# A change to a kernel

A Trainium2 kernel in raw Bass. Each change is traced through the code before it is run; then its result is given, and at the end why.

## The inputs

From the reference program:

~~~python
kernel_name = 'mk_sandwich_d1_jaxref_r8_1c8e9f'
_drawn_inputs = setup_inputs
def setup_inputs(seed: int=0):
    np.random.seed(seed)
    _w = jnp.asarray
    def _L0_attn_setup():
        import jax, jax.numpy as jnp
        import numpy as np
        import math
        D_MODEL = 256
        N_HEADS = 16
        D_HEAD = 128
        BATCH = 2
        SEQ = 256
        key = jax.random.key(seed)
        ks = jax.random.split(key, 5)
        std = 0.02
        x = jax.random.normal(ks[0], (BATCH, SEQ, D_MODEL), dtype=jnp.float32)
        W_Q = std * jax.random.normal(ks[1], (N_HEADS, D_HEAD, D_MODEL), dtype=jnp.float32)
        W_K = std * jax.random.normal(ks[2], (N_HEADS, D_HEAD, D_MODEL), dtype=jnp.float32)
        W_V = std * jax.random.normal(ks[3], (N_HEADS, D_HEAD, D_MODEL), dtype=jnp.float32)
        W_O = std * jax.random.normal(ks[4], (N_HEADS, D_MODEL, D_HEAD), dtype=jnp.float32)
        return {'x': x, 'W_Q': W_Q, 'W_K': W_K, 'W_V': W_V, 'W_O': W_O}
    _L0_attn_in = _L0_attn_setup()
    def _L0_ffn_setup():
        import jax, jax.numpy as jnp
        import numpy as np
        TOP_K = 8
        key = jax.random.key(seed)
        k1, k2, k3 = jax.random.split(key, 3)
        B, S, H, E = (4, 512, 256, 64)
        hidden_states = jax.random.normal(k1, (B, S, H), dtype=jnp.float32)
        router_weight = jax.random.normal(k2, (E, H), dtype=jnp.float32)
        router_bias = jnp.zeros((E,), dtype=jnp.float32)
        expert_bias = jax.random.normal(k3, (E, H), dtype=jnp.float32) * 0.1
        return {'hidden_states': hidden_states, 'router_weight': router_weight, 'router_bias': router_bias, 'expert_bias': expert_bias}
    _L0_ffn_in = _L0_ffn_setup()
    _d = {'L0_attn_x': _L0_attn_in['x'], 'L0_attn_W_Q': _L0_attn_in['W_Q'], 'L0_attn_W_K': _L0_attn_in['W_K'], 'L0_attn_W_V': _L0_attn_in['W_V'], 'L0_attn_W_O': _L0_attn_in['W_O'], 'L0_ffn_router_weight': _L0_ffn_in['router_weight'], 'L0_ffn_router_bias': _L0_ffn_in['router_bias'], 'L0_ffn_expert_bias': _L0_ffn_in['expert_bias']}
    _x0 = _d['L0_attn_x']
    _d['L0_attn_x'] = jax.random.normal(jax.random.fold_in(jax.random.key(seed), 1), (4, 256, 256), dtype=_x0.dtype)
    del _x0
    return _d
def setup_inputs(seed=0):
    import zlib
    import numpy as np
    out = dict(_drawn_inputs(seed))
    spreads = {'L0_ffn_router_bias': (0.0, 0.1)}
    factors = {}
    for name, (base, spread) in spreads.items():
        noise = np.random.default_rng([zlib.crc32(name.encode()), seed]).standard_normal(out[name].shape)
        drawn = base * np.exp(spread * noise) if base else spread * noise
        out[name] = jnp.asarray(drawn.astype(out[name].dtype))
    for name, factor in factors.items():
        out[name] = (out[name] * factor).astype(out[name].dtype)
    return out
~~~

## The kernel

This version passes the check below. Parts that the changes do not touch are left out, as marked.

~~~python
from contextlib import ExitStack
import concourse.bass as bass
from concourse import mybir
F32 = mybir.dt.float32
F16 = mybir.dt.float16
ALU = mybir.AluOpType
ACT = mybir.ActivationFunctionType
AX = mybir.AxisListType.X
P = 128
B, SEQ, D = 4, 256, 256
HEADS, DH = 16, 128
EXPERTS, TOP_K = 64, 8
KD = D // P
TILES = B * SEQ // P
UNITS = B * HEADS
ITER = 8
LAST = UNITS // ITER - 1
WCOLS = 3 * D + D
QW, KW, VW, OW = 0, D, 2 * D, 3 * D
STAGE = 8
EARLY = 4
EPS = 1e-5
NEG = -1.0e9
X_SCALE = 8.0
W_SCALE = 64.0
QKV_DOWN = 0.125
QKV_SCALE = X_SCALE * W_SCALE * QKV_DOWN
P_SCALE = 16384.0
Z_DOWN = 1.0 / 16384.0
A_SCALE = QKV_SCALE * W_SCALE
S_SCALE = float(DH) ** -0.5 / QKV_SCALE ** 2
MASK = NEG / S_SCALE
HUGE = 3.0e38
STRUCK = -3.0e38
def is_int(v):
    return isinstance(v, int)
def positive(count):
    return not is_int(count) or count > 0
def in_register(eng, count):
    return count if is_int(count) else eng.to_reg(count)
def layer_kernel(nc, x, weights, router_w, router_b, expert_b, out):
    x_dram = x.rearrange("(t p) d -> p t d", p=P)
    out_dram = out.rearrange("(t p) d -> p t d", p=P)
    with ExitStack() as ctx:
        def sb(name, shape, dt):
            return ctx.enter_context(nc.sbuf_tensor(name, shape, dt))
        def pb(name, cols=512):
            return ctx.enter_context(nc.psum_tensor(name, [P, cols], F32))
        def sem(name):
            return ctx.enter_context(nc.semaphore(name))
        x_sb = sb("x_sb", [P, TILES, D], F32)
# ... lines 52 to 70 left out
        attn = sb("attn", [P, TILES, D], F32)
# ... lines 72 to 81 left out
        norm_of = {}
        for who in ["x0", "x1"] + [f"{s}{lane}" for s in ("attn", "mid", "mix") for lane in lanes]:
# ... lines 84 to 88 left out
        x_mid = [sb(f"x_mid{i}", [P, D], F32) for i in lanes]
# ... lines 90 to 95 left out
        top = [sb(f"top{i}", [P, TOP_K], F32) for i in lanes]
        struck = [sb(f"struck{i}", [P, EXPERTS], F32) for i in lanes]
        chosen = [sb(f"chosen{i}", [P, P], F32) for i in lanes]
        top_sum = [sb(f"top_sum{i}", [P, 1], F32) for i in lanes]
        chosenT = [sb(f"chosenT{i}", [P, P], F32) for i in lanes]
        y_sb = [sb(f"y_sb{i}", [P, D], F32) for i in lanes]
# ... lines 102 to 159 left out
        stats_of = {s: sem(f"stats_{s}") for s in ("x", "attn", "mid", "mix")}
# ... lines 161 to 176 left out
        def all_units(eng, unit):
            for U in (-2, -1):
                unit(U // ITER, U % ITER)
            for t in (0, 1):
                for k in range(ITER):
                    unit(t, k)
            with eng.Fori(2, LAST) as t:
                for k in range(ITER):
                    unit(t, k)
            for k in range(ITER):
                unit(LAST, k)
            unit(LAST + 1, 0)
        def exists(t, k, ahead):
            return not is_int(t) or 0 <= ITER * t + k + ahead < UNITS
        def is_last(t):
            return is_int(t) and t == LAST
        def number(t, k, ahead=0):
            return t * ITER + (k + ahead)
        def pair_number(t, k):
            return t * (ITER // 2) + k // 2
        X_TILE_AT = {2 * i - 3: i for i in range(2, TILES)}
        def moments(dve, who, lane, src, count):
            bn6, mv, _, _ = norm_of[f"{who}{lane}"]
            nc.vector.bn_stats(bn6[:, :], src).then_inc(stats_of[who], 1)
            n = in_register(dve, count)
            dve.wait_ge(x_loaded[0], 16)
            dve.wait_ge(stats_of[who], n)
            nc.vector.bn_aggr(mv[:, :], bn6[:, :]).then_inc(moments_of[who], 1)
        def inverse_deviation(pool, who, lane, eps, scale, count):
            _, mv, var, rstd = norm_of[f"{who}{lane}"]
            n = in_register(pool, count)
            pool.wait_ge(consts_ready, 2)
            if who == "mix":
                pool.wait_ge(mix_eps_ready, n)
            pool.wait_ge(moments_of[who], n)
            nc.gpsimd.tensor_scalar(var[:, :], mv[:, 1:2], eps, scale, ALU.add, ALU.mult).then_inc(var_of[who], 1)
            pool.wait_ge(var_of[who], count)
            nc.gpsimd.tensor_tensor(rstd[:, :], var[:, :], minus_half[:, :], ALU.pow).then_inc(rstd_of[who], 1)
        def normalised(dve, who, lane, dst, src, count, done):
            _, mv, _, rstd = norm_of[f"{who}{lane}"]
            dve.wait_ge(rstd_of[who], count)
            nc.vector.tensor_scalar(dst, src, mv[:, 0:1], rstd[:, 0:1], ALU.subtract, ALU.mult).then_inc(done, 1)
        @block.sync
        def _(sp):
            sp.dma_start(x_sb[:, 0:2, :], x_dram[:, 0:2, :]).then_inc(x_loaded[0], 16)
            for h in range(HEADS):
                if h >= STAGE:
                    sp.wait_ge(qk_weights_split, h - STAGE + 1)
                    if h - STAGE < EARLY:
                        sp.wait_ge(vo_weights_split, h - STAGE + 1)
                    else:
                        sp.wait_ge(vo_weights_low, h - STAGE + 1 - EARLY)
                sp.dma_start(w_raw[:, h % STAGE, :], weights[h]).then_inc(w_loaded[h], 16)
                if 1 <= h < B:
                    sp.dma_start(x_sb[:, 2 * h:2 * h + 2, :], x_dram[:, 2 * h:2 * h + 2, :]).then_inc(x_loaded[h], 16)
                if h == B:
                    sp.dma_start(rw_sb[:, :, :], router_w).then_inc(small_loaded, 16)
                    sp.dma_start(rb_sb[:, :], router_b).then_inc(small_loaded, 16)
                    sp.dma_start(eb_sb[:, :], expert_b).then_inc(small_loaded, 16)
            with sp.Fori(0, TILES) as e:
                sp.wait_ge(out_ready, e + 1)
                sp.dma_start(out_dram[:, bass.ds(e, 1), :], out_sb[:, bass.ds(e, 1), :]).then_inc(out_stored, 16)
            sp.wait_ge(out_stored, 16 * TILES)
        @block.gpsimd
        def _(pool):
# ... lines 242 to 247 left out
            def token_rstd(i):
                inverse_deviation(pool, "x", i % 2, EPS, X_SCALE ** -2, i + 1)
# ... lines 250 to 255 left out
            nc.gpsimd.memset(averager[:, :], 1.0 / D).then_inc(consts_ready, 1)
            nc.gpsimd.memset(attn[:, :, :], 0.0).then_inc(attn_cleared, 1)
            for lane in lanes:
                nc.gpsimd.memset(chosen[lane][:, :], 0.0).then_inc(attn_cleared, 1)
            def finish(lane, e, step):
                if step == 0:
                    inverse_deviation(pool, "attn", lane, EPS * A_SCALE ** 2, 1.0, e + 1)
                if step == 1:
                    pool.wait_ge(attn_normed, e + 1)
                    nc.gpsimd.tensor_tensor(x_mid[lane][:, :], attn_n[lane][:, :], x_sb[:, e, :],
                                            ALU.add).then_inc(mid_ready, 1)
                if step == 2:
                    inverse_deviation(pool, "mid", lane, EPS, 1.0, e + 1)
                if step == 3:
                    inverse_deviation(pool, "mix", lane, mix_eps[lane][:, 0:1], 1.0, e + 1)
                if step == 5:
                    n = in_register(pool, e + 1)
                    pool.wait_ge(consts_ready, 2)
                    pool.wait_ge(expo_ready, n)
                    nc.gpsimd.tensor_scalar(mix_eps[lane][:, :], expo_sum[lane][:, :], expo_sum[lane][:, 0:1], EPS,
                                            ALU.mult, ALU.mult).then_inc(mix_eps_ready, 1)
                if step == 4:
                    _, mv, _, rstd = norm_of[f"mix{lane}"]
                    n = in_register(pool, e + 1)
                    pool.wait_ge(consts_ready, 2)
                    pool.wait_ge(rstd_of["mix"], n)
                    nc.gpsimd.tensor_scalar(mix_shift[:, :], mv[:, 0:1], rstd[:, 0:1], -1.0,
                                            ALU.mult, ALU.mult).then_inc(mix_shift_ready, 1)
                    n = in_register(pool, e + 1)
                    pool.wait_ge(consts_ready, 2)
                    pool.wait_ge(mix_shift_ready, n)
                    nc.gpsimd.tensor_scalar(y_n[lane][:, :], y_sb[lane][:, :], rstd[:, 0:1], mix_shift[:, 0:1],
                                            ALU.mult, ALU.add).then_inc(y_normed, 1)
                    pool.wait_ge(y_normed, e + 1)
                    nc.gpsimd.tensor_tensor(out_sb[:, e, :], y_n[lane][:, :], x_mid[lane][:, :],
                                            ALU.add).then_inc(out_ready, 1)
            def unit(t, k):
                U = number(t, k)
                if is_int(t) and EARLY <= U + 6 < HEADS:
                    h = U + 6
                    pool.wait_ge(w_loaded[h], 16)
                    nc.gpsimd.tensor_scalar(w_raw[:, h % STAGE, VW:WCOLS], w_raw[:, h % STAGE, VW:WCOLS], W_SCALE,
                                            1.0, ALU.mult, ALU.mult).then_inc(vo_weights_scaled, 1)
                    nc.gpsimd.tensor_scalar(w_hi[:, h, 0:VW], w_raw[:, h % STAGE, 0:VW], W_SCALE, 1.0,
                                            ALU.mult, ALU.mult).then_inc(w_hi_by_pool, 1)
                if exists(t, k, 1):
                    n = in_register(pool, U + 2)
                    pool.wait_ge(consts_ready, 2)
                    pool.wait_ge(sums_inverted, n)
                    s = (k + 1) % 2
                    nc.gpsimd.tensor_scalar(probs[:, s, 0:P], probs[:, s, 0:P], inv_sum[:, s, 0:1], P_SCALE,
                                            ALU.mult, ALU.mult)
                    nc.gpsimd.tensor_scalar(probs[:, s, P:3 * P], probs[:, s, P:3 * P], inv_sum[:, s, 1:2], P_SCALE,
                                            ALU.mult, ALU.mult).then_inc(probs_scaled, 1)
                if is_int(t) and EARLY <= U + 4 < HEADS:
                    h = U + 4
                    pool.wait_ge(vo_weights_high, h + 1 - EARLY)
                    nc.gpsimd.tensor_tensor(w_lo[:, h, VW:WCOLS], w_raw[:, h % STAGE, VW:WCOLS],
                                            w_hi[:, h, VW:WCOLS], ALU.subtract).then_inc(vo_weights_low, 1)
                if is_int(t) and U in X_TILE_AT:
                    token_rstd(X_TILE_AT[U])
                if not is_int(t) or 2 <= t <= LAST:
                    for at, step in ((1, 0), (1, 1), (2, 2), (6, 5)) + (() if is_last(t) else ((7, 3), (7, 4))):
                        if k == at:
                            finish(0, t - 2, step)
            all_units(pool, unit)
            finish(0, TILES - 3, 3)
            finish(1, TILES - 2, 0)
            finish(2, TILES - 1, 0)
            finish(1, TILES - 2, 2)
            finish(2, TILES - 1, 2)
            finish(0, TILES - 3, 4)
            for step in (5, 3):
                for lane in (1, 2):
                    finish(lane, TILES - 3 + lane, step)
        @block.scalar
        def _(act):
            def weights_high(h, first, end):
                act.wait_ge(w_loaded[h], 16)
                nc.scalar.activation(w_hi[:, h, first:end], w_raw[:, h, first:end], ACT.Copy,
                                     scale=W_SCALE).then_inc(w_hi_by_act, 1)
            def tokens_high(i):
                act.wait_ge(x_turned, i + 1)
                nc.scalar.activation(xT_hi[:, :, i * P:(i + 1) * P],
                                     aux_ps[i == 1][:, 0:D].rearrange("p (c n) -> p c n", c=KD),
                                     ACT.Copy).then_inc(x_hi_done, 1)
            def finish(lane, e, step):
                if step == 0:
                    act.wait_ge(mid_turned, e + 1)
                    nc.scalar.activation(midT[lane][:, :, :],
                                         aux_of_lane[lane][:, 0:D].rearrange("p (c n) -> p c n", c=KD),
                                         ACT.Copy).then_inc(midT_ready, 1)
                if step == 1:
                    act.wait_ge(logit_max_found, e + 1)
                    nc.scalar.activation(expo[lane][:, :], logit[lane][:, :], ACT.Exp, bias=logit_nmax[lane][:, :],
                                         accum_out=expo_sum[lane][:, :]).then_inc(expo_ready, 1)
                if step == 2:
                    act.wait_ge(chosen_turned, e + 1)
                    nc.scalar.activation(chosenT[lane][:, :], aux_of_lane[lane][:, 320:320 + P],
                                         ACT.Copy).then_inc(chosenT_ready, 1)
            def unit(t, k):
                U = number(t, k)
                in_finish = not is_int(t) or 2 <= t <= LAST
                if exists(t, k, -1):
                    act.wait_ge(z_summed, U)
                    nc.scalar.activation(z_hi[:, (k + 1) % 2, :], z_ps[:, 0:SEQ], ACT.Copy,
                                         scale=Z_DOWN).then_inc(z_hi_done, 1)
                if in_finish and k == 4:
                    finish(0, t - 2, 0)
                if in_finish and k == 7 and not is_last(t):
                    finish(0, t - 2, 2)
                if exists(t, k, 0):
                    act.wait_ge(probs_turned, U + 1)
                    nc.scalar.activation(pT_hi[:, k % 2, :], pT_ps[:, 0:3 * P], ACT.Copy).then_inc(pT_hi_done, 1)
                if k == 7 and is_last(t):
                    finish(0, t - 2, 2)
                if exists(t, k, 1):
                    act.wait_ge(neg_max_ready, U + 2)
                    s = (k + 1) % 2
                    nc.scalar.activation(probs[:, s, 0:P], neg_scores[:, s, 0:P], ACT.Exp, bias=neg_max[:, s, 0:1],
                                         scale=-1.0, accum_out=row_sum[:, s, 0:1])
                    nc.scalar.activation(probs[:, s, P:3 * P], neg_scores[:, s, P:3 * P], ACT.Exp,
                                         bias=neg_max[:, s, 1:2], scale=-1.0,
                                         accum_out=row_sum[:, s, 1:2]).then_inc(probs_exped, 1)
                if exists(t, k, 2):
                    act.wait_ge(qk_projected, U + 3)
                    nc.scalar.activation(qk_hi[:, k % 2, :], qk_ps[:, :], ACT.Copy,
                                         scale=QKV_DOWN).then_inc(qk_hi_done, 1)
                if in_finish and k == 5:
                    finish(0, t - 2, 1)
                if is_int(t) and U - 3 in X_TILE_AT:
                    tokens_high(X_TILE_AT[U - 3])
                if k % 2 and exists(t, k, 1):
                    act.wait_ge(v_projected, pair_number(t, k) + 2)
                    nc.scalar.activation(v_hi[:, (k // 2 + 1) % 2, :, :, :],
                                         v_ps[(k // 2 + 1) % 2][:, :].rearrange("p (m h n) -> p m h n", m=2, h=2),
                                         ACT.Copy,
                                         scale=QKV_DOWN).then_inc(v_hi_done, 1)
                if is_int(t) and U < 0:
                    weights_high(U + 4, 0, VW)
                    weights_high(U + 4, VW, WCOLS)
                if is_int(t) and EARLY <= U + 5 < HEADS:
                    h = U + 5
                    act.wait_ge(vo_weights_scaled, h + 1 - EARLY)
                    nc.scalar.activation(w_hi[:, h, VW:WCOLS], w_raw[:, h % STAGE, VW:WCOLS],
                                         ACT.Copy).then_inc(vo_weights_high, 1)
# ... lines 402 to 405 left out
            weights_high(0, VW, WCOLS)
            weights_high(1, VW, WCOLS)
            all_units(act, unit)
            for step in range(3):
                for lane in (1, 2):
                    finish(lane, TILES - 3 + lane, step)
        @block.vector
        def _(dve):
            def weights_low(h, first, end, high_done, count, split):
                dve.wait_ge(high_done, count)
                nc.vector.scalar_tensor_tensor(out=w_lo[:, h, first:end], in0=w_raw[:, h % STAGE, first:end],
                                               scalar=W_SCALE, in1=w_hi[:, h, first:end], op0=ALU.mult,
                                               op1=ALU.subtract).then_inc(split, 1)
            def token_moments(i):
                dve.wait_ge(x_loaded[i // 2], 16)
                moments(dve, "x", i % 2, x_sb[:, i, :], i + 1)
            def token_normalise(i):
                normalised(dve, "x", i % 2, xn[:, i % 2, :], x_sb[:, i, :], i + 1, x_normed)
            def tokens_low(i):
                dve.wait_ge(x_hi_done, i + 1)
                nc.vector.scalar_tensor_tensor(out=xT_lo[:, :, i * P:(i + 1) * P],
                                               in0=aux_ps[i == 1][:, 0:D].rearrange("p (c n) -> p c n", c=KD),
                                               scalar=1.0, in1=xT_hi[:, :, i * P:(i + 1) * P],
                                               op0=ALU.mult, op1=ALU.subtract).then_inc(x_split, 1)
            def add_attention(t):
                dve.wait_ge(o_summed, t)
                first = (t - 1) // 2 * 2
                tiles = attn[:, bass.ds(first, 2), :]
                nc.vector.tensor_tensor(tiles, o_ps[:, :].rearrange("p (a d) -> p a d", a=2), tiles,
                                        ALU.add).then_inc(attn_added, 1)
            def add_last_head():
                for a in range(2):
                    dve.wait_ge(o_summed, LAST + 2 + a)
                    nc.vector.tensor_tensor(attn[:, TILES - 2 + a, :], last_o[a][:, 0:D], attn[:, TILES - 2 + a, :],
                                            ALU.add).then_inc(attn_added, 1)
                    finish(1 + a, TILES - 2 + a, 0)
            def finish(lane, e, step):
                if step == 0:
                    dve.wait_ge(attn_added, e + 2 if lane == 0 else e + 3)
                    moments(dve, "attn", lane, attn[:, e, :], e + 1)
                if step == 1:
                    normalised(dve, "attn", lane, attn_n[lane][:, :], attn[:, e, :], e + 1, attn_normed)
                if step == 2:
                    dve.wait_ge(mid_ready, e + 1)
                    moments(dve, "mid", lane, x_mid[lane][:, :], e + 1)
                if step == 3:
                    normalised(dve, "mid", lane, h_sb[lane][:, :], x_mid[lane][:, :], e + 1, h_ready)
                if step == 4:
                    _, _, _, rstd = norm_of[f"mid{lane}"]
                    dve.wait_ge(rstd_of["mid"], e + 1)
                    dve.wait_ge(logits_ready, e + 1)
                    nc.vector.scalar_tensor_tensor(out=logit[lane][:, :], in0=aux_of_lane[lane][:, D:D + EXPERTS],
                                                   scalar=rstd[:, 0:1], in1=rb_sb[:, :], op0=ALU.mult,
                                                   op1=ALU.add).then_inc(logit_biased, 1)
                    dve.wait_ge(logit_biased, e + 1)
                    nc.vector.tensor_reduce(logit_nmax[lane][:, :], logit[lane][:, :], AX, ALU.max,
                                            negate=True).then_inc(logit_max_found, 1)
                if step == 5:
                    n = in_register(dve, e + 1)
                    dve.wait_ge(x_loaded[0], 16)
                    dve.wait_ge(logit_biased, n)
                    nc.vector.max(top[lane][:, :], logit[lane][:, :]).then_inc(top_found, 1)
                    n = in_register(dve, e + 1)
                    dve.wait_ge(x_loaded[0], 16)
                    dve.wait_ge(top_found, n)
                    nc.vector.match_replace(struck[lane][:, :], top[lane][:, :], logit[lane][:, :],
                                            STRUCK).then_inc(top_struck, 1)
                if step == 6:
                    dve.wait_ge(expo_ready, e + 1)
                    dve.wait_ge(top_struck, e + 1)
                    nc.vector.scalar_tensor_tensor(out=chosen[lane][:, 0:EXPERTS], in0=struck[lane][:, :],
                                                   scalar=STRUCK / 2, in1=expo[lane][:, :], op0=ALU.is_lt,
                                                   op1=ALU.mult).then_inc(chosen_ready, 1)
                    dve.wait_ge(chosen_ready, e + 1)
                    nc.vector.reduce_sum(top_sum[lane][:, :], chosen[lane][:, 0:EXPERTS],
                                         AX).then_inc(top_summed, 1)
                if step == 7:
                    dve.wait_ge(mix_ready, e + 1)
                    dve.wait_ge(top_summed, e + 1)
                    nc.vector.scalar_tensor_tensor(out=y_sb[lane][:, :], in0=h_sb[lane][:, :],
                                                   scalar=top_sum[lane][:, 0:1], in1=aux_of_lane[lane][:, 0:D],
                                                   op0=ALU.mult, op1=ALU.add).then_inc(y_ready, 1)
                if step == 8:
                    dve.wait_ge(y_ready, e + 1)
                    moments(dve, "mix", lane, y_sb[lane][:, :], e + 1)
                if step == 10:
                    dve.wait_ge(attn_normed, e + 1)
                    nc.vector.tensor_tensor(x_mid[lane][:, :], attn_n[lane][:, :], x_sb[:, e, :],
                                            ALU.add).then_inc(mid_ready, 1)
                if step == 9:
                    normalised(dve, "mix", lane, y_n[lane][:, :], y_sb[lane][:, :], e + 1, y_normed)
                    dve.wait_ge(y_normed, e + 1)
                    nc.vector.tensor_tensor(out_sb[:, e, :], y_n[lane][:, :], x_mid[lane][:, :],
                                            ALU.add).then_inc(out_ready, 1)
            def centre_router():
# ... lines 501 to 505 left out
            def v_low(G, slot):
                dve.wait_ge(v_hi_done, G + 1)
                nc.vector.scalar_tensor_tensor(out=v_lo[:, slot, :, :, :].rearrange("p m h n -> p (m h n)"),
                                               in0=v_ps[slot][:, :], scalar=QKV_DOWN,
                                               in1=v_hi[:, slot, :, :, :].rearrange("p m h n -> p (m h n)"),
                                               op0=ALU.mult, op1=ALU.subtract).then_inc(v_split, 1)
            def unit(t, k):
                U = number(t, k)
                in_finish = not is_int(t) or 2 <= t <= LAST
                if exists(t, k, -1):
                    dve.wait_ge(z_hi_done, U)
                    nc.vector.scalar_tensor_tensor(out=z_lo[:, (k + 1) % 2, :], in0=z_ps[:, 0:SEQ], scalar=Z_DOWN,
                                                   in1=z_hi[:, (k + 1) % 2, :], op0=ALU.mult,
                                                   op1=ALU.subtract).then_inc(z_split, 1)
# ... lines 520 to 538 left out
                if is_int(t) and 4 <= U + 4 < HEADS:
                    weights_low(U + 4, 0, VW, w_hi_by_pool, U + 1, qk_weights_split)
                if in_finish:
                    for at, step in ((1, 0), (3, 3), (5, 4)) + (() if is_last(t) else ((6, 6), (7, 7))):
                        if k == at:
                            finish(0, t - 2, step)
                if exists(t, k, 1):
                    dve.wait_ge(probs_exped, U + 2)
                    nc.vector.reciprocal(inv_sum[:, s, :], row_sum[:, s, :]).then_inc(sums_inverted, 1)
                if exists(t, k, 2):
                    dve.wait_ge(qk_hi_done, U + 3)
# ... lines 550 to 560 left out
                if is_int(t) and U == HEADS - 1:
                    centre_router()
                if k == 7 and is_last(t):
                    add_attention(t + 1)
                if is_int(t) and t > LAST:
                    finish(0, TILES - 3, 8)
                    add_last_head()
                elif k == 0 and not (is_int(t) and t < 1):
                    if is_int(t) and t == 1:
                        dve.wait_ge(attn_cleared, 1 + len(lanes))
                    add_attention(t)
                if in_finish:
                    for at, step in ((1, 1), (2, 2), (5, 5)) + (((6, 6), (7, 7)) if is_last(t) else ((7, 8),)):
                        if k == at:
                            finish(0, t - 2, step)
            token_moments(0)
            token_moments(1)
            token_normalise(0)
# ... lines 579 to 583 left out
            weights_low(0, VW, WCOLS, w_hi_by_act, 3, vo_weights_split)
            weights_low(1, VW, WCOLS, w_hi_by_act, 4, vo_weights_split)
            all_units(dve, unit)
            for lane, step in ((1, 1), (1, 10), (1, 2), (2, 1), (2, 10), (2, 2), (1, 4), (1, 3), (1, 5), (2, 4),
                               (1, 6), (2, 3), (2, 5), (2, 6), (1, 7), (1, 8), (2, 7), (2, 8), (1, 9), (2, 9)):
                finish(lane, TILES - 3 + lane, step)
        @block.tensor
        def _(pe):
            SPLIT = ((0, 0), (0, 1), (1, 0))
            SPLIT_CHUNKS = [(0, j, c) for c in range(KD) for j in (0, 1)] + [(1, 0, c) for c in range(KD)]
# ... lines 594 to 599 left out
            def place(t, k, ahead, half, batch, next_half, next_batch):
                if is_int(t):
                    return (ITER * t + k + ahead) % HEADS, (ITER * t + k + ahead) // HEADS
                if k + ahead < 0:
                    return next_half * ITER + (k + ahead + ITER), None
                if k + ahead < ITER:
                    return half * ITER + (k + ahead), batch
                return next_half * ITER + (k + ahead - ITER), next_batch
# ... lines 608 to 611 left out
                                               ident[:, :])
                last.then_inc(x_turned, 1)
            def finish(lane, e, step):
                if step == 0:
                    pe.wait_ge(mid_ready, e + 1)
                    for c in range(KD):
                        last = nc.tensor.transpose(aux_of_lane[lane][:, c * P:(c + 1) * P],
                                                   x_mid[lane][:, c * P:(c + 1) * P], ident[:, :])
                    last.then_inc(mid_turned, 1)
                if step == 1:
                    pe.wait_ge(midT_ready, e + 1)
                    for c in range(KD):
                        last = nc.tensor.matmul(aux_of_lane[lane][:, D:D + EXPERTS], midT[lane][:, c, :],
                                                rw_mid[:, c, :],
                                                start=(c == 0), stop=(c == KD - 1))
                    last.then_inc(logits_ready, 1)
                if step == 2:
                    pe.wait_ge(chosen_ready, e + 1)
                    nc.tensor.transpose(aux_of_lane[lane][:, 320:320 + P], chosen[lane][:, :],
                                        ident[:, :]).then_inc(chosen_turned, 1)
                if step == 3:
                    pe.wait_ge(chosenT_ready, e + 1)
                    nc.tensor.matmul(aux_of_lane[lane][:, 0:D], chosenT[lane][0:EXPERTS, :], eb_sb[:, :],
                                     start=True, stop=True).then_inc(mix_ready, 1)
            def unit(t, k):
                U = number(t, k)
                if is_int(t):
                    half = batch = next_half = next_batch = None
                else:
                    half, batch, next_half, next_batch = regs
                where = (half, batch, next_half, next_batch)
# ... lines 643 to 661 left out
                    last.then_inc(probs_turned, 1)
                if not is_int(t) or 2 <= t <= LAST:
                    if k == 7:
                        finish(0, t - 2, 2 if is_last(t) else 3)
                if exists(t, k, 2):
                    h, b = place(t, k, 2, *where)
                    if is_int(t):
# ... lines 669 to 715 left out
                if is_int(t) and U == HEADS - 1:
                    pe.wait_ge(x_split, TILES)
                    pe.wait_ge(consts_ready, 4)
                    pe.wait_ge(small_loaded, 16 * 3)
                    for c in range(KD):
                        last = nc.tensor.matmul(aux_ps[0][:, D:D + EXPERTS], averager[:, :], rw_sb[:, c, :],
                                                start=(c == 0), stop=(c == KD - 1))
                    last.then_inc(router_averaged, 1)
                if not is_int(t) or 2 <= t <= LAST:
                    for at, step in ((3, 0), (4, 1)) + (((7, 3),) if is_last(t) else ((6, 2),)):
                        if k == at:
                            finish(0, t - 2, step)
                if exists(t, k, 0):
                    pe.wait_ge(pT_split, U + 1)
                    pe.wait_ge(v_split, pair_number(t, k) + 1)
# ... lines 731 to 751 left out
            for k in range(ITER):
                unit(LAST, k)
            unit(LAST + 1, 0)
            for step in range(4):
                for lane in (1, 2):
                    finish(lane, TILES - 3 + lane, step)
def kernel(**inputs):
    import numpy as _np
# ... lines 760 to 775 left out
    for name, a in (("x", x), ("weights", weights), ("router_w", router_w), ("router_b", router_b),
                    ("expert_b", expert_b)):
        arrays[f"in_{name}_dram"] = a
        args.append(nc.dram_tensor(f"in_{name}_dram", a.shape, F32, kind="ExternalInput").ap())
    args.append(nc.dram_tensor("out_0_dram", (B * SEQ, D), F32, kind="ExternalOutput").ap())
# ... lines 781 to 784 left out
~~~

## The check

Each version is built for the chip and then run in the instruction-level simulator with its race detector on. The run must end, and the outputs must be finite and agree with the reference within bounds. A version can fail by a data race, a semaphore race, a deadlock, NaN or inf, wrong values, a read of memory that it has not written, or a refusal by the build. The simulator fills memory that was never written with NaN and refuses most reads of bytes that still belong to an earlier tile.

## Change 1, to the kernel above

~~~diff
--- before.py
+++ after.py
@@ -195,9 +195,10 @@
         def pair_number(t, k):
             return t * (ITER // 2) + k // 2
         X_TILE_AT = {2 * i - 3: i for i in range(2, TILES)}
-        def moments(dve, who, lane, src, count):
+        def stats(who, lane, src):
+            nc.vector.bn_stats(norm_of[f"{who}{lane}"][0][:, :], src).then_inc(stats_of[who], 1)
+        def moments(dve, who, lane, count):
             bn6, mv, _, _ = norm_of[f"{who}{lane}"]
-            nc.vector.bn_stats(bn6[:, :], src).then_inc(stats_of[who], 1)
             n = in_register(dve, count)
             dve.wait_ge(x_loaded[0], 16)
             dve.wait_ge(stats_of[who], n)
@@ -258,23 +259,23 @@
             for lane in lanes:
                 nc.gpsimd.memset(chosen[lane][:, :], 0.0).then_inc(attn_cleared, 1)
             def finish(lane, e, step):
-                if step == 0:
+                if step == "attn rstd":
                     inverse_deviation(pool, "attn", lane, EPS * A_SCALE ** 2, 1.0, e + 1)
-                if step == 1:
+                if step == "residual":
                     pool.wait_ge(attn_normed, e + 1)
                     nc.gpsimd.tensor_tensor(x_mid[lane][:, :], attn_n[lane][:, :], x_sb[:, e, :],
                                             ALU.add).then_inc(mid_ready, 1)
-                if step == 2:
+                if step == "mid rstd":
                     inverse_deviation(pool, "mid", lane, EPS, 1.0, e + 1)
-                if step == 3:
+                if step == "mix rstd":
                     inverse_deviation(pool, "mix", lane, mix_eps[lane][:, 0:1], 1.0, e + 1)
-                if step == 5:
+                if step == "mix eps":
                     n = in_register(pool, e + 1)
                     pool.wait_ge(consts_ready, 2)
                     pool.wait_ge(expo_ready, n)
                     nc.gpsimd.tensor_scalar(mix_eps[lane][:, :], expo_sum[lane][:, :], expo_sum[lane][:, 0:1], EPS,
                                             ALU.mult, ALU.mult).then_inc(mix_eps_ready, 1)
-                if step == 4:
+                if step == "output":
                     _, mv, _, rstd = norm_of[f"mix{lane}"]
                     n = in_register(pool, e + 1)
                     pool.wait_ge(consts_ready, 2)
@@ -315,17 +316,17 @@
                 if is_int(t) and U in X_TILE_AT:
                     token_rstd(X_TILE_AT[U])
                 if not is_int(t) or 2 <= t <= LAST:
-                    for at, step in ((1, 0), (1, 1), (2, 2), (6, 5)) + (() if is_last(t) else ((7, 3), (7, 4))):
+                    for at, step in ((1, "attn rstd"), (1, "residual"), (2, "mid rstd"), (6, "mix eps")) + (() if is_last(t) else ((7, "mix rstd"), (7, "output"))):
                         if k == at:
                             finish(0, t - 2, step)
             all_units(pool, unit)
-            finish(0, TILES - 3, 3)
-            finish(1, TILES - 2, 0)
-            finish(2, TILES - 1, 0)
-            finish(1, TILES - 2, 2)
-            finish(2, TILES - 1, 2)
-            finish(0, TILES - 3, 4)
-            for step in (5, 3):
+            finish(0, TILES - 3, "mix rstd")
+            finish(1, TILES - 2, "attn rstd")
+            finish(2, TILES - 1, "attn rstd")
+            finish(1, TILES - 2, "mid rstd")
+            finish(2, TILES - 1, "mid rstd")
+            finish(0, TILES - 3, "output")
+            for step in ("mix eps", "mix rstd"):
                 for lane in (1, 2):
                     finish(lane, TILES - 3 + lane, step)
         @block.scalar
@@ -340,16 +341,16 @@
                                      aux_ps[i == 1][:, 0:D].rearrange("p (c n) -> p c n", c=KD),
                                      ACT.Copy).then_inc(x_hi_done, 1)
             def finish(lane, e, step):
-                if step == 0:
+                if step == "copy mid":
                     act.wait_ge(mid_turned, e + 1)
                     nc.scalar.activation(midT[lane][:, :, :],
                                          aux_of_lane[lane][:, 0:D].rearrange("p (c n) -> p c n", c=KD),
                                          ACT.Copy).then_inc(midT_ready, 1)
-                if step == 1:
+                if step == "exponentials":
                     act.wait_ge(logit_max_found, e + 1)
                     nc.scalar.activation(expo[lane][:, :], logit[lane][:, :], ACT.Exp, bias=logit_nmax[lane][:, :],
                                          accum_out=expo_sum[lane][:, :]).then_inc(expo_ready, 1)
-                if step == 2:
+                if step == "copy chosen":
                     act.wait_ge(chosen_turned, e + 1)
                     nc.scalar.activation(chosenT[lane][:, :], aux_of_lane[lane][:, 320:320 + P],
                                          ACT.Copy).then_inc(chosenT_ready, 1)
@@ -361,14 +362,14 @@
                     nc.scalar.activation(z_hi[:, (k + 1) % 2, :], z_ps[:, 0:SEQ], ACT.Copy,
                                          scale=Z_DOWN).then_inc(z_hi_done, 1)
                 if in_finish and k == 4:
-                    finish(0, t - 2, 0)
+                    finish(0, t - 2, "copy mid")
                 if in_finish and k == 7 and not is_last(t):
-                    finish(0, t - 2, 2)
+                    finish(0, t - 2, "copy chosen")
                 if exists(t, k, 0):
                     act.wait_ge(probs_turned, U + 1)
                     nc.scalar.activation(pT_hi[:, k % 2, :], pT_ps[:, 0:3 * P], ACT.Copy).then_inc(pT_hi_done, 1)
                 if k == 7 and is_last(t):
-                    finish(0, t - 2, 2)
+                    finish(0, t - 2, "copy chosen")
                 if exists(t, k, 1):
                     act.wait_ge(neg_max_ready, U + 2)
                     s = (k + 1) % 2
@@ -382,7 +383,7 @@
                     nc.scalar.activation(qk_hi[:, k % 2, :], qk_ps[:, :], ACT.Copy,
                                          scale=QKV_DOWN).then_inc(qk_hi_done, 1)
                 if in_finish and k == 5:
-                    finish(0, t - 2, 1)
+                    finish(0, t - 2, "exponentials")
                 if is_int(t) and U - 3 in X_TILE_AT:
                     tokens_high(X_TILE_AT[U - 3])
                 if k % 2 and exists(t, k, 1):
@@ -406,7 +407,7 @@
             weights_high(0, VW, WCOLS)
             weights_high(1, VW, WCOLS)
             all_units(act, unit)
-            for step in range(3):
+            for step in ("copy mid", "exponentials", "copy chosen"):
                 for lane in (1, 2):
                     finish(lane, TILES - 3 + lane, step)
         @block.vector
@@ -418,7 +419,8 @@
                                                op1=ALU.subtract).then_inc(split, 1)
             def token_moments(i):
                 dve.wait_ge(x_loaded[i // 2], 16)
-                moments(dve, "x", i % 2, x_sb[:, i, :], i + 1)
+                stats("x", i % 2, x_sb[:, i, :])
+                moments(dve, "x", i % 2, i + 1)
             def token_normalise(i):
                 normalised(dve, "x", i % 2, xn[:, i % 2, :], x_sb[:, i, :], i + 1, x_normed)
             def tokens_low(i):
@@ -438,62 +440,71 @@
                     dve.wait_ge(o_summed, LAST + 2 + a)
                     nc.vector.tensor_tensor(attn[:, TILES - 2 + a, :], last_o[a][:, 0:D], attn[:, TILES - 2 + a, :],
                                             ALU.add).then_inc(attn_added, 1)
-                    finish(1 + a, TILES - 2 + a, 0)
             def finish(lane, e, step):
-                if step == 0:
+                if step == "attn stats":
                     dve.wait_ge(attn_added, e + 2 if lane == 0 else e + 3)
-                    moments(dve, "attn", lane, attn[:, e, :], e + 1)
-                if step == 1:
+                    stats("attn", lane, attn[:, e, :])
+                if step == "attn moments":
+                    moments(dve, "attn", lane, e + 1)
+                if step == "norm attn":
                     normalised(dve, "attn", lane, attn_n[lane][:, :], attn[:, e, :], e + 1, attn_normed)
-                if step == 2:
+                if step == "mid stats":
                     dve.wait_ge(mid_ready, e + 1)
-                    moments(dve, "mid", lane, x_mid[lane][:, :], e + 1)
-                if step == 3:
+                    stats("mid", lane, x_mid[lane][:, :])
+                if step == "mid moments":
+                    moments(dve, "mid", lane, e + 1)
+                if step == "norm mid":
                     normalised(dve, "mid", lane, h_sb[lane][:, :], x_mid[lane][:, :], e + 1, h_ready)
-                if step == 4:
+                if step == "logits":
                     _, _, _, rstd = norm_of[f"mid{lane}"]
                     dve.wait_ge(rstd_of["mid"], e + 1)
                     dve.wait_ge(logits_ready, e + 1)
                     nc.vector.scalar_tensor_tensor(out=logit[lane][:, :], in0=aux_of_lane[lane][:, D:D + EXPERTS],
                                                    scalar=rstd[:, 0:1], in1=rb_sb[:, :], op0=ALU.mult,
                                                    op1=ALU.add).then_inc(logit_biased, 1)
+                if step == "negate max":
                     dve.wait_ge(logit_biased, e + 1)
                     nc.vector.tensor_reduce(logit_nmax[lane][:, :], logit[lane][:, :], AX, ALU.max,
                                             negate=True).then_inc(logit_max_found, 1)
-                if step == 5:
+                if step == "top":
                     n = in_register(dve, e + 1)
                     dve.wait_ge(x_loaded[0], 16)
                     dve.wait_ge(logit_biased, n)
                     nc.vector.max(top[lane][:, :], logit[lane][:, :]).then_inc(top_found, 1)
+                if step == "strike":
                     n = in_register(dve, e + 1)
                     dve.wait_ge(x_loaded[0], 16)
                     dve.wait_ge(top_found, n)
                     nc.vector.match_replace(struck[lane][:, :], top[lane][:, :], logit[lane][:, :],
                                             STRUCK).then_inc(top_struck, 1)
-                if step == 6:
+                if step == "choose":
                     dve.wait_ge(expo_ready, e + 1)
                     dve.wait_ge(top_struck, e + 1)
                     nc.vector.scalar_tensor_tensor(out=chosen[lane][:, 0:EXPERTS], in0=struck[lane][:, :],
                                                    scalar=STRUCK / 2, in1=expo[lane][:, :], op0=ALU.is_lt,
                                                    op1=ALU.mult).then_inc(chosen_ready, 1)
+                if step == "sum top":
                     dve.wait_ge(chosen_ready, e + 1)
                     nc.vector.reduce_sum(top_sum[lane][:, :], chosen[lane][:, 0:EXPERTS],
                                          AX).then_inc(top_summed, 1)
-                if step == 7:
+                if step == "mix":
                     dve.wait_ge(mix_ready, e + 1)
                     dve.wait_ge(top_summed, e + 1)
                     nc.vector.scalar_tensor_tensor(out=y_sb[lane][:, :], in0=h_sb[lane][:, :],
                                                    scalar=top_sum[lane][:, 0:1], in1=aux_of_lane[lane][:, 0:D],
                                                    op0=ALU.mult, op1=ALU.add).then_inc(y_ready, 1)
-                if step == 8:
+                if step == "mix stats":
                     dve.wait_ge(y_ready, e + 1)
-                    moments(dve, "mix", lane, y_sb[lane][:, :], e + 1)
-                if step == 10:
+                    stats("mix", lane, y_sb[lane][:, :])
+                if step == "mix moments":
+                    moments(dve, "mix", lane, e + 1)
+                if step == "residual":
                     dve.wait_ge(attn_normed, e + 1)
                     nc.vector.tensor_tensor(x_mid[lane][:, :], attn_n[lane][:, :], x_sb[:, e, :],
                                             ALU.add).then_inc(mid_ready, 1)
-                if step == 9:
+                if step == "norm mix":
                     normalised(dve, "mix", lane, y_n[lane][:, :], y_sb[lane][:, :], e + 1, y_normed)
+                if step == "output":
                     dve.wait_ge(y_normed, e + 1)
                     nc.vector.tensor_tensor(out_sb[:, e, :], y_n[lane][:, :], x_mid[lane][:, :],
                                             ALU.add).then_inc(out_ready, 1)
@@ -539,7 +550,7 @@
                 if is_int(t) and 4 <= U + 4 < HEADS:
                     weights_low(U + 4, 0, VW, w_hi_by_pool, U + 1, qk_weights_split)
                 if in_finish:
-                    for at, step in ((1, 0), (3, 3), (5, 4)) + (() if is_last(t) else ((6, 6), (7, 7))):
+                    for at, step in ((1, "attn stats"), (1, "attn moments"), (3, "norm mid"), (5, "logits"), (5, "negate max")) + (() if is_last(t) else ((6, "choose"), (6, "sum top"), (7, "mix"))):
                         if k == at:
                             finish(0, t - 2, step)
                 if exists(t, k, 1):
@@ -563,14 +574,15 @@
                 if k == 7 and is_last(t):
                     add_attention(t + 1)
                 if is_int(t) and t > LAST:
-                    finish(0, TILES - 3, 8)
+                    finish(0, TILES - 3, "mix stats")
+                    finish(0, TILES - 3, "mix moments")
                     add_last_head()
                 elif k == 0 and not (is_int(t) and t < 1):
                     if is_int(t) and t == 1:
                         dve.wait_ge(attn_cleared, 1 + len(lanes))
                     add_attention(t)
                 if in_finish:
-                    for at, step in ((1, 1), (2, 2), (5, 5)) + (((6, 6), (7, 7)) if is_last(t) else ((7, 8),)):
+                    for at, step in ((1, "norm attn"), (2, "mid stats"), (2, "mid moments"), (5, "top")) + (((6, "choose"), (6, "sum top"), (7, "mix")) if is_last(t) else ((7, "mix stats"), (7, "mix moments"))):
                         if k == at:
                             finish(0, t - 2, step)
             token_moments(0)
@@ -584,9 +596,11 @@
             weights_low(0, VW, WCOLS, w_hi_by_act, 3, vo_weights_split)
             weights_low(1, VW, WCOLS, w_hi_by_act, 4, vo_weights_split)
             all_units(dve, unit)
-            for lane, step in ((1, 1), (1, 10), (1, 2), (2, 1), (2, 10), (2, 2), (1, 4), (1, 3), (1, 5), (2, 4),
-                               (1, 6), (2, 3), (2, 5), (2, 6), (1, 7), (1, 8), (2, 7), (2, 8), (1, 9), (2, 9)):
-                finish(lane, TILES - 3 + lane, step)
+            for step in ("attn stats", "attn moments", "norm attn", "residual", "mid stats", "mid moments", "logits",
+                         "negate max", "norm mid", "top", "strike", "choose", "sum top", "mix", "mix stats",
+                         "mix moments", "norm mix", "output"):
+                for lane in (1, 2):
+                    finish(lane, TILES - 3 + lane, step)
         @block.tensor
         def _(pe):
             SPLIT = ((0, 0), (0, 1), (1, 0))
@@ -612,24 +626,24 @@
                                                ident[:, :])
                 last.then_inc(x_turned, 1)
             def finish(lane, e, step):
-                if step == 0:
+                if step == "turn mid":
                     pe.wait_ge(mid_ready, e + 1)
                     for c in range(KD):
                         last = nc.tensor.transpose(aux_of_lane[lane][:, c * P:(c + 1) * P],
                                                    x_mid[lane][:, c * P:(c + 1) * P], ident[:, :])
                     last.then_inc(mid_turned, 1)
-                if step == 1:
+                if step == "route":
                     pe.wait_ge(midT_ready, e + 1)
                     for c in range(KD):
                         last = nc.tensor.matmul(aux_of_lane[lane][:, D:D + EXPERTS], midT[lane][:, c, :],
                                                 rw_mid[:, c, :],
                                                 start=(c == 0), stop=(c == KD - 1))
                     last.then_inc(logits_ready, 1)
-                if step == 2:
+                if step == "turn chosen":
                     pe.wait_ge(chosen_ready, e + 1)
                     nc.tensor.transpose(aux_of_lane[lane][:, 320:320 + P], chosen[lane][:, :],
                                         ident[:, :]).then_inc(chosen_turned, 1)
-                if step == 3:
+                if step == "mix":
                     pe.wait_ge(chosenT_ready, e + 1)
                     nc.tensor.matmul(aux_of_lane[lane][:, 0:D], chosenT[lane][0:EXPERTS, :], eb_sb[:, :],
                                      start=True, stop=True).then_inc(mix_ready, 1)
@@ -662,7 +676,7 @@
                     last.then_inc(probs_turned, 1)
                 if not is_int(t) or 2 <= t <= LAST:
                     if k == 7:
-                        finish(0, t - 2, 2 if is_last(t) else 3)
+                        finish(0, t - 2, "turn chosen" if is_last(t) else "mix")
                 if exists(t, k, 2):
                     h, b = place(t, k, 2, *where)
                     if is_int(t):
@@ -722,7 +736,7 @@
                                                 start=(c == 0), stop=(c == KD - 1))
                     last.then_inc(router_averaged, 1)
                 if not is_int(t) or 2 <= t <= LAST:
-                    for at, step in ((3, 0), (4, 1)) + (((7, 3),) if is_last(t) else ((6, 2),)):
+                    for at, step in ((3, "turn mid"), (4, "route")) + (((7, "mix"),) if is_last(t) else ((6, "turn chosen"),)):
                         if k == at:
                             finish(0, t - 2, step)
                 if exists(t, k, 0):
@@ -752,7 +766,7 @@
             for k in range(ITER):
                 unit(LAST, k)
             unit(LAST + 1, 0)
-            for step in range(4):
+            for step in ("turn mid", "route", "turn chosen", "mix"):
                 for lane in (1, 2):
                     finish(lane, TILES - 3 + lane, step)
 def kernel(**inputs):
~~~

### Trace

1. The hunks in order.
 - Helpers: `moments` loses its `bn_stats`; the new `stats(who, lane, src)` issues it and increments `stats_of[who]`.
 - GpSimd `finish`: steps 0, 1, 2, 3, 5, 4 become "attn rstd", "residual", "mid rstd", "mix rstd", "mix eps", "output". The unit list and tail calls are renamed in the same order.
 - ScalarE `finish`: 0, 1, 2 become "copy mid", "exponentials", "copy chosen"; the tail tuple likewise.
 - VectorE `token_moments`: `stats`, then `moments`.
 - `add_last_head`: the call `finish(1 + a, TILES - 2 + a, 0)` is removed.
 - VectorE `finish`: steps 0, 2, 4, 5, 6, 8, 9 are each cut in two; 10 becomes "residual". Semaphores that the halves increment: `stats_of`, `moments_of`, `logit_biased`, `logit_max_found`, `top_found`, `top_struck`, `chosen_ready`, `top_summed`, `y_normed`, `out_ready`.
 - VectorE unit lists: both `in_finish` lists rewritten, as well as the `t > LAST` branch.
 - VectorE tail: a pair list becomes eighteen step names times lanes 1 and 2.
 - TensorE `finish`: 0..3 become "turn mid", "route", "turn chosen", "mix"; unit and tail calls renamed.
 - No buffer is added and no shape or PSUM column changes.

2. `stats` and `moments`. `stats` writes `norm_of[...][0]`, the `bn6` that `moments` reads, and increments `stats_of[who]`. `moments` still has `dve.wait_ge(stats_of[who], n)` ahead of `bn_aggr`. For tokens, i = 0: `stats_x` becomes 1 and the wait is for 1; i = 1: 2 against 2. `src` is guarded by `dve.wait_ge(x_loaded[i // 2], 16)`, which stays in front. The stream is the same as before.

3. GpSimd names. Calls in the unit: (1, "attn rstd"), (1, "residual"), (2, "mid rstd"), (6, "mix eps"), and for t < 7 (7, "mix rstd"), (7, "output"). Each string has a matching `if`. The old 5 was the eps step and is now "mix eps"; the old 4 was the output and is "output". The tail keeps 3, 0, 0, 2, 2, 4, then (5, 3) by lane. All six map.

4. ScalarE names. k = 4 "copy mid", k = 5 "exponentials", k = 7 "copy chosen", with `range(3)` replaced in the same order. TensorE: (3, "turn mid"), (4, "route"), then "turn chosen" or "mix", as before. Both streams are unchanged. Lines 402 to 405, 643 to 661 and 669 to 715 are left out; they are untouched by the diff.

5. Removed call in `add_last_head`. Does anything between the two `attn_added` increments depend on it? `attn_added` counts `add_attention(1)` to `add_attention(7)` = 7, `add_attention(8)` = 8, then 9 and 10 from the last head. The tail "attn stats" waits for `e + 3`: e = 6 gives 9, e = 7 gives 10. Both increments precede the tail in VectorE's own stream, so the wait can be met. GpSimd's "attn rstd" for lanes 1 and 2 waits for `moments_of["attn"]` 7 and 8, which the tail's "attn moments" supply. GpSimd is at that point after "mix rstd" of tile 5, which needs `moments_of["mix"]` = 6 from the `t > LAST` branch, earlier on VectorE. No cycle there.

6. Tail order, lane by lane. "attn stats" 1, 2 raise `stats_attn` to 7, 8; "attn moments" wait for 7 then 8, with separate `bn6` per lane. "residual" brings `mid_ready` to 7, 8; TensorE "turn mid" follows, then ScalarE "copy mid", TensorE "route", VectorE "logits". "negate max" feeds "exponentials"; "strike" comes after "top" and before "choose". "output" waits for `y_normed` 7 and 8. GpSimd's "output" of tile 5 is issued before its tail "mix rstd" of lane 1, on which "norm mix" waits through `rstd_of["mix"]` 7, so its increment of `y_normed` to 6 comes first. The tail list contains every half.

7. Unit lists, every old step against its new halves. Old first list: 0 → "attn stats", "attn moments"; 3 → "norm mid"; 4 → "logits", "negate max"; 6 → "choose", "sum top"; 7 → "mix". All present. Old second list: 1 → "norm attn"; 2 → "mid stats", "mid moments"; 5 → `(5, "top")`; then 6 and 7 for the last t, or 8 → "mix stats", "mix moments". The old step 5 held both `nc.vector.max` and `nc.vector.match_replace`. The new second half is `if step == "strike":`. Is "strike" called anywhere in the unit? Neither list has it. VectorE lines 520 to 538 and 550 to 560 are left out, but the diff does not touch them, so they cannot use a name new with this change.

8. What the missing half does. `top_struck` is incremented by `match_replace(...).then_inc(top_struck, 1)` alone among printed lines, inside "strike". First trip of the `Fori(2, LAST)` loop: t = 2, e = 0. At k = 5 "logits" takes `logit_biased` to 1, "negate max" runs, and "top" takes `top_found` to 1. At k = 6 "choose" passes `dve.wait_ge(expo_ready, e + 1)` and then stands at `dve.wait_ge(top_struck, e + 1)`, needing 1 with the semaphore at 0. The only increments, in the tail for e = 6 and e = 7, come after this wait in VectorE's own instruction stream. They would give at most 2, so later trips (t = 5, e = 3, needing 4; t = 7, e = 5, needing 6) could not be met either.

9. Could something fail before that wait? `struck[0]` is never written in the loop, but its reader sits behind the blocked wait, so no unwritten read occurs. Before t = 2 only the token path differs in source, and step 2 leaves its stream unchanged. At k = 1, 2, 3 and 5 of t = 2 the printed VectorE order and waits match the old ones, minus `match_replace`. With VectorE held, `chosen_ready` stays 0, so TensorE stops at "turn chosen"; ScalarE and GpSimd stop behind the later missing increments.

10. Weighing. The renames, the split and the new tail hold together. The dropped "strike" in the unit list leaves "choose" waiting for a `top_struck` increment that comes only later on the same engine, certain on every schedule from tile 0. The forecast is a hang at t = 2, k = 6.

Verdict before the run: it deadlocks (chance of passing: 2 in 100).

### Result

The version deadlocked.

~~~text
DeadlockException: Deadlock detected!
simulate(): machine quiescent with 19 timeline(s) still parked — deadlock:
  core 0 I-1440: parked on SemWait { wait: SyncWait { sync_type: semaphore, id: 161, ant_name: Some("top_struck"), wait_mode: sem_ge_reg, wait_value: None, wait_reg: Some("DVE_tmp_1306") }, receive_overhead_ns: 7 }
  core 0 I-3366: parked on SemWait { wait: SyncWait { sync_type: semaphore, id: 162, ant_name: Some("chosen_ready"), wait_mode: sem_ge_reg, wait_value: None, wait_reg: Some("PE_tmp_3027") }, receive_overhead_ns: 29 }
  core 0 I-369: parked on SemWait { wait: SyncWait { sync_type: semaphore, id: 152, ant_name: Some("sums_inverted"), wait_mode: sem_ge_reg, wait_value: None, wait_reg: Some("Pool_tmp_365") }, receive_overhead_ns: 35 }
  core 0 I-3882: parked on SemWait { wait: SyncWait { sync_type: semaphore, id: 131, ant_name: Some("out_ready"), wait_mode: sem_ge_reg, wait_value: None, wait_reg: Some("SP_tmp_96") }, receive_overhead_ns: 0 }
  core 0 I-827: parked on SemWait { wait: SyncWait { sync_type: semaphore, id: 187, ant_name: Some("z_summed"), wait_mode: sem_ge_reg, wait_value: None, wait_reg: Some("Activation_tmp_794") }, receive_overhead_ns: 8 }
[cut]
~~~

## Trying a fix

Steps 7 and 8 found this fault. The message's `DVE_tmp_1306` wait on `top_struck` is "choose" without "strike" before it; the `PE_tmp_3027` wait on `chosen_ready` follows from it. The unit list must issue "strike" once per tile, between "top" and "choose".

~~~diff
--- before.py
+++ after.py
@@ -583,5 +583,5 @@
                     add_attention(t)
                 if in_finish:
-                    for at, step in ((1, "norm attn"), (2, "mid stats"), (2, "mid moments"), (5, "top")) + (((6, "choose"), (6, "sum top"), (7, "mix")) if is_last(t) else ((7, "mix stats"), (7, "mix moments"))):
+                    for at, step in ((1, "norm attn"), (2, "mid stats"), (2, "mid moments"), (5, "top"), (5, "strike")) + (((6, "choose"), (6, "sum top"), (7, "mix")) if is_last(t) else ((7, "mix stats"), (7, "mix moments"))):
                         if k == at:
                             finish(0, t - 2, step)
~~~

With "strike" at k = 5, `top_struck` reaches e + 1 for tiles 0 to 5 before "choose" at k = 6, and the tail brings it to 7 and 8. The unit stream is then that of the passing kernel. The remaining risk is the interleaved tail, which the deadlock kept from running: its per-lane buffers are separate and its producers precede its waits, so a second fault is unlikely, though left-out lines are not checked. Chance of passing: 93 in 100.

The patched version passed the check.

The run confirms that the added "strike" at k = 5 cures the fault: every `top_struck` wait is met, and the tail of change 1, left as it was, also runs clean in the simulator; the patched version was not run on a chip. The patch adds no order beyond that of the kernel before the change and gives up no part of the split. The printed call lists show no other dropped half. One sentence of the try goes too far: the unit stream is not wholly that of the passing kernel, since `add_last_head`, called in the unit at `t > LAST`, no longer issues the `bn_stats` and `bn_aggr` of the last two tiles, which the tail now issues.

## Why change 1 failed

The deciding rule, from the code, is that a wait needs an increment that does not itself lie behind that wait. Before change 1, one step held both `nc.vector.max` and `nc.vector.match_replace`, so a list that named it could not issue one without the other. A chip would hang too: the Trainium skill (debugging hangs) lists unsatisfiable semaphore waits as a cause. No chip run is shown.

The trace in hindsight. The forecast of the trace was right, and steps 7 and 8 decided it. Recounted: `attn_added` runs 7, 8, 9, 10; the tail has eighteen names; the two tail strikes give at most 2. Step 8 calls t = 7 a later trip, although it is unrolled after the `Fori` loop. The result bears out step 9: nothing failed before the blocked wait, and TensorE did park on `chosen_ready`. Step 7 touched left-out Vector lines, but rested soundly on their being unchanged while "strike" is a new name. The patched version keeps the changed tail and the shortened `add_last_head`, so its pass bears out steps 5 and 6 in the simulator.

To carry over. When one step of a dispatched helper is split into two named steps, check that every path that ran the old step still runs both halves, and that no half's semaphore increment lies behind a wait that needs it.
